# DLRM tower: 16-bit transposes of the gathered rows, a new transpose schedule, and a last block spread over freed PSUM banks

A Trainium2 kernel in raw Bass, reviewed for correctness before it was run.

## The reference

~~~python
import numpy as np
import jax
import jax.numpy as jnp
def _softmax(x, axis=-1):
    return jax.nn.softmax(x, axis=axis)
def _gelu(x):
    return jax.nn.gelu(x, approximate=True)
def _silu(x):
    return jax.nn.silu(x)
def _sigmoid(x):
    return jax.nn.sigmoid(x)
def _layernorm(x, axis=-1, eps=1e-05):
    m = jnp.mean(x, axis=axis, keepdims=True)
    v = jnp.var(x, axis=axis, keepdims=True)
    return (x - m) / jnp.sqrt(v + eps)
def _scatter_add(tgt, idx, src, axis=0):
    return tgt.at[idx].add(src)
def _segment_sum(src, seg, n):
    return jax.ops.segment_sum(src, seg, n)
kernel_name = 'mk_dlrm_tower_d1_rec_r8_44c2a1'
def setup_inputs(seed: int=0):
    np.random.seed(seed)
    _w = jnp.asarray
    def _rec_inputs():
        import jax
        import jax.numpy as jnp
        _tk = jax.random.key(seed)
        dense_ctx = jax.random.normal(jax.random.fold_in(_tk, 190), (512, 16), jnp.float32)
        ids = jnp.stack([jax.random.randint(jax.random.fold_in(_tk, 200 + f), (512,), 0, v, jnp.int32) for f, v in enumerate([1000, 125000, 1000, 1000, 1000, 1250, 1000, 1000, 1000, 1250, 12500, 1250, 1000, 12500, 1250, 1250, 1250, 12500, 1250, 1000, 12500, 1000, 12500, 1000, 12500, 1000, 12500, 1000, 1000, 1000, 12500, 1000])], axis=1)
        tbl_0 = 0.05 * jax.random.normal(jax.random.fold_in(_tk, 500 + 0), (1000, 128), jnp.float32)
        tbl_1 = 0.05 * jax.random.normal(jax.random.fold_in(_tk, 500 + 1), (125000, 128), jnp.float32)
        tbl_2 = 0.05 * jax.random.normal(jax.random.fold_in(_tk, 500 + 2), (1000, 128), jnp.float32)
        tbl_3 = 0.05 * jax.random.normal(jax.random.fold_in(_tk, 500 + 3), (1000, 128), jnp.float32)
        tbl_4 = 0.05 * jax.random.normal(jax.random.fold_in(_tk, 500 + 4), (1000, 128), jnp.float32)
        tbl_5 = 0.05 * jax.random.normal(jax.random.fold_in(_tk, 500 + 5), (1250, 128), jnp.float32)
        tbl_6 = 0.05 * jax.random.normal(jax.random.fold_in(_tk, 500 + 6), (1000, 128), jnp.float32)
        tbl_7 = 0.05 * jax.random.normal(jax.random.fold_in(_tk, 500 + 7), (1000, 128), jnp.float32)
        tbl_8 = 0.05 * jax.random.normal(jax.random.fold_in(_tk, 500 + 8), (1000, 128), jnp.float32)
        tbl_9 = 0.05 * jax.random.normal(jax.random.fold_in(_tk, 500 + 9), (1250, 128), jnp.float32)
        tbl_10 = 0.05 * jax.random.normal(jax.random.fold_in(_tk, 500 + 10), (12500, 128), jnp.float32)
        tbl_11 = 0.05 * jax.random.normal(jax.random.fold_in(_tk, 500 + 11), (1250, 128), jnp.float32)
        tbl_12 = 0.05 * jax.random.normal(jax.random.fold_in(_tk, 500 + 12), (1000, 128), jnp.float32)
        tbl_13 = 0.05 * jax.random.normal(jax.random.fold_in(_tk, 500 + 13), (12500, 128), jnp.float32)
        tbl_14 = 0.05 * jax.random.normal(jax.random.fold_in(_tk, 500 + 14), (1250, 128), jnp.float32)
        tbl_15 = 0.05 * jax.random.normal(jax.random.fold_in(_tk, 500 + 15), (1250, 128), jnp.float32)
        tbl_16 = 0.05 * jax.random.normal(jax.random.fold_in(_tk, 500 + 16), (1250, 128), jnp.float32)
        tbl_17 = 0.05 * jax.random.normal(jax.random.fold_in(_tk, 500 + 17), (12500, 128), jnp.float32)
        tbl_18 = 0.05 * jax.random.normal(jax.random.fold_in(_tk, 500 + 18), (1250, 128), jnp.float32)
        tbl_19 = 0.05 * jax.random.normal(jax.random.fold_in(_tk, 500 + 19), (1000, 128), jnp.float32)
        tbl_20 = 0.05 * jax.random.normal(jax.random.fold_in(_tk, 500 + 20), (12500, 128), jnp.float32)
        tbl_21 = 0.05 * jax.random.normal(jax.random.fold_in(_tk, 500 + 21), (1000, 128), jnp.float32)
        tbl_22 = 0.05 * jax.random.normal(jax.random.fold_in(_tk, 500 + 22), (12500, 128), jnp.float32)
        tbl_23 = 0.05 * jax.random.normal(jax.random.fold_in(_tk, 500 + 23), (1000, 128), jnp.float32)
        tbl_24 = 0.05 * jax.random.normal(jax.random.fold_in(_tk, 500 + 24), (12500, 128), jnp.float32)
        tbl_25 = 0.05 * jax.random.normal(jax.random.fold_in(_tk, 500 + 25), (1000, 128), jnp.float32)
        tbl_26 = 0.05 * jax.random.normal(jax.random.fold_in(_tk, 500 + 26), (12500, 128), jnp.float32)
        tbl_27 = 0.05 * jax.random.normal(jax.random.fold_in(_tk, 500 + 27), (1000, 128), jnp.float32)
        tbl_28 = 0.05 * jax.random.normal(jax.random.fold_in(_tk, 500 + 28), (1000, 128), jnp.float32)
        tbl_29 = 0.05 * jax.random.normal(jax.random.fold_in(_tk, 500 + 29), (1000, 128), jnp.float32)
        tbl_30 = 0.05 * jax.random.normal(jax.random.fold_in(_tk, 500 + 30), (12500, 128), jnp.float32)
        tbl_31 = 0.05 * jax.random.normal(jax.random.fold_in(_tk, 500 + 31), (1000, 128), jnp.float32)
        _rk = jax.random.fold_in(_tk, 7)
        W_top1 = 0.0441942 * jax.random.normal(jax.random.fold_in(_tk, 801), (512, 512), jnp.float32)
        W_top2 = 0.0441942 * jax.random.normal(jax.random.fold_in(_tk, 802), (512, 256), jnp.float32)
        W_top3 = 0.0625 * jax.random.normal(jax.random.fold_in(_tk, 803), (256, 1), jnp.float32)
        b_top1 = jnp.zeros((512,), jnp.float32)
        b_top2 = jnp.zeros((256,), jnp.float32)
        return (dense_ctx, ids, tbl_0, tbl_1, tbl_2, tbl_3, tbl_4, tbl_5, tbl_6, tbl_7, tbl_8, tbl_9, tbl_10, tbl_11, tbl_12, tbl_13, tbl_14, tbl_15, tbl_16, tbl_17, tbl_18, tbl_19, tbl_20, tbl_21, tbl_22, tbl_23, tbl_24, tbl_25, tbl_26, tbl_27, tbl_28, tbl_29, tbl_30, tbl_31, W_top1, b_top1, W_top2, b_top2, W_top3)
    dense_ctx, ids, tbl_0, tbl_1, tbl_2, tbl_3, tbl_4, tbl_5, tbl_6, tbl_7, tbl_8, tbl_9, tbl_10, tbl_11, tbl_12, tbl_13, tbl_14, tbl_15, tbl_16, tbl_17, tbl_18, tbl_19, tbl_20, tbl_21, tbl_22, tbl_23, tbl_24, tbl_25, tbl_26, tbl_27, tbl_28, tbl_29, tbl_30, tbl_31, W_top1, b_top1, W_top2, b_top2, W_top3 = _rec_inputs()
    def _L0_rec_setup():
        import jax, jax.numpy as jnp
        import numpy as np
        N_FEATS = 32
        EMBED_D = 128
        BATCH = 2048
        SELF_INTERACTION = False
        key = jax.random.key(seed)
        x = jax.random.normal(key, (BATCH, N_FEATS, EMBED_D), dtype=jnp.float32)
        return {'x': x}
    _L0_rec_all = _L0_rec_setup()
    _L0_rec_in = {k: v for k, v in _L0_rec_all.items() if k in ()}
    del _L0_rec_all
    return {'dense_ctx': dense_ctx, 'ids': ids, 'tbl_0': tbl_0, 'tbl_1': tbl_1, 'tbl_2': tbl_2, 'tbl_3': tbl_3, 'tbl_4': tbl_4, 'tbl_5': tbl_5, 'tbl_6': tbl_6, 'tbl_7': tbl_7, 'tbl_8': tbl_8, 'tbl_9': tbl_9, 'tbl_10': tbl_10, 'tbl_11': tbl_11, 'tbl_12': tbl_12, 'tbl_13': tbl_13, 'tbl_14': tbl_14, 'tbl_15': tbl_15, 'tbl_16': tbl_16, 'tbl_17': tbl_17, 'tbl_18': tbl_18, 'tbl_19': tbl_19, 'tbl_20': tbl_20, 'tbl_21': tbl_21, 'tbl_22': tbl_22, 'tbl_23': tbl_23, 'tbl_24': tbl_24, 'tbl_25': tbl_25, 'tbl_26': tbl_26, 'tbl_27': tbl_27, 'tbl_28': tbl_28, 'tbl_29': tbl_29, 'tbl_30': tbl_30, 'tbl_31': tbl_31, 'W_top1': W_top1, 'b_top1': b_top1, 'W_top2': W_top2, 'b_top2': b_top2, 'W_top3': W_top3}
def reference(dense_ctx, ids, tbl_0, tbl_1, tbl_2, tbl_3, tbl_4, tbl_5, tbl_6, tbl_7, tbl_8, tbl_9, tbl_10, tbl_11, tbl_12, tbl_13, tbl_14, tbl_15, tbl_16, tbl_17, tbl_18, tbl_19, tbl_20, tbl_21, tbl_22, tbl_23, tbl_24, tbl_25, tbl_26, tbl_27, tbl_28, tbl_29, tbl_30, tbl_31, W_top1, b_top1, W_top2, b_top2, W_top3):
    import jax
    import jax.numpy as jnp
    def _L0_rec_ref(x):
        import jax, jax.numpy as jnp
        import numpy as np
        N_FEATS = 32
        EMBED_D = 128
        BATCH = 2048
        SELF_INTERACTION = False
        B, N, D = x.shape
        dot = jnp.einsum('bnd,bmd->bnm', x, x)
        k = 0 if SELF_INTERACTION else 1
        iu, ju = jnp.triu_indices(N, k=k)
        flat = dot[:, iu, ju]
        return flat
    e = jnp.stack([tbl_0[ids[:, 0]], tbl_1[ids[:, 1]], tbl_2[ids[:, 2]], tbl_3[ids[:, 3]], tbl_4[ids[:, 4]], tbl_5[ids[:, 5]], tbl_6[ids[:, 6]], tbl_7[ids[:, 7]], tbl_8[ids[:, 8]], tbl_9[ids[:, 9]], tbl_10[ids[:, 10]], tbl_11[ids[:, 11]], tbl_12[ids[:, 12]], tbl_13[ids[:, 13]], tbl_14[ids[:, 14]], tbl_15[ids[:, 15]], tbl_16[ids[:, 16]], tbl_17[ids[:, 17]], tbl_18[ids[:, 18]], tbl_19[ids[:, 19]], tbl_20[ids[:, 20]], tbl_21[ids[:, 21]], tbl_22[ids[:, 22]], tbl_23[ids[:, 23]], tbl_24[ids[:, 24]], tbl_25[ids[:, 25]], tbl_26[ids[:, 26]], tbl_27[ids[:, 27]], tbl_28[ids[:, 28]], tbl_29[ids[:, 29]], tbl_30[ids[:, 30]], tbl_31[ids[:, 31]]], axis=1)
    z = _L0_rec_ref(e)
    z = z.reshape(z.shape[0], -1)
    h = jnp.concatenate([z, dense_ctx], axis=1)
    h = jnp.maximum(h @ W_top1 + b_top1, 0.0)
    h = jnp.maximum(h @ W_top2 + b_top2, 0.0)
    y = h @ W_top3
    return y
_drawn_inputs = setup_inputs
def setup_inputs(seed=0):
    import zlib
    import numpy as np
    out = dict(_drawn_inputs(seed))
    spreads = {'b_top1': (0.0, 0.1), 'b_top2': (0.0, 0.1)}
    factors = {}
    for name, (base, spread) in spreads.items():
        noise = np.random.default_rng([zlib.crc32(name.encode()), seed]).standard_normal(out[name].shape)
        drawn = base * np.exp(spread * noise) if base else spread * noise
        out[name] = jnp.asarray(drawn.astype(out[name].dtype))
    for name, factor in factors.items():
        out[name] = (out[name] * factor).astype(out[name].dtype)
    return out
~~~

## The kernel before

This version passed the check below.

~~~python
from contextlib import ExitStack
import numpy as np
import concourse.bass as bass
from concourse import mybir
P = 128
F = 32
S = 512
HALF = F // 2
N_SMALL = 8
N_GATHER = F - N_SMALL
GROUP = 16
CHUNKS = GROUP * N_GATHER // P
N_GROUPS = S // GROUP
RING = 18
BATCH = 64
GPB = BATCH // GROUP
N_BATCH = S // BATCH
QUADS = BATCH // 4
BLOCK = 128
N_BLOCK = S // BLOCK
KT = 4
T_SLOTS = 3
SHIFT = [(r + HALF) % F for r in range(F)]
ALU = mybir.AluOpType
ACT = mybir.ActivationFunctionType
F32 = mybir.dt.float32
F16 = mybir.dt.float16
BF16 = mybir.dt.bfloat16
I32 = mybir.dt.int32
U16 = mybir.dt.uint16
U8 = mybir.dt.uint8
def small_features(rows):
    return sorted(sorted(range(F), key=lambda f: (rows[f], f))[:N_SMALL])
def build(nc, rows, table, gather_ids, gather_base, small_ids, row_ids, low_mask, dense_mask,
          dense, identity, w1, b1, w2, b2, w3, out):
    small = small_features(rows)
    first_row = [sum(rows[:f]) for f in range(F)]
    H1 = w1.shape[2]
    H2 = w2.shape[2]
    M1, M2 = H1 // P, H2 // P
    RPP = row_ids.shape[1]
    small_parts = [rows[f] // RPP for f in small]
    with ExitStack() as ctx:
        def sb(name, shape, dt=F32):
            return ctx.enter_context(nc.sbuf_tensor(name, shape, dt))
        def psum(name, shape):
            return ctx.enter_context(nc.psum_tensor(name, shape, F32))
        def sem(name):
            return ctx.enter_context(nc.semaphore(name))
        ident = sb("ident", [P, P])
        raw_ids = sb("raw_ids", [P, N_GROUPS * CHUNKS], I32)
        base_ids = sb("base_ids", [P, N_GROUPS * CHUNKS], I32)
        row_of = sb("row_of", [P, N_GROUPS * CHUNKS], I32)
        rows_in = sb("rows_in", [P, RING, CHUNKS, P])
        small_bc = sb("small_bc", [P, N_SMALL, S], I32)
        small_half = sb("small_half", [P, 2, S], F16)
        row_num = sb("row_num", [P, RPP])
        tab = sb("tab", [P, T_SLOTS, RPP, P])
        tab_top = tab[:].rearrange("p b r d -> p b (r d)").bitcast(BF16).rearrange(
            "p b (r d h) -> p b r d h", d=P, h=2)[:, :, :, :, 1]
        tab_byte = tab[:].rearrange("p b r d -> p b (r d)").bitcast(U8).rearrange(
            "p b (w y) -> p b w y", y=4)
        byte1 = sb("byte1", [P, 2, RPP * P], BF16)
        byte0 = sb("byte0", [P, 2, RPP * P], BF16)
        onehot = sb("onehot", [P, 2, RPP, S], BF16)
        et_padded = sb("et_padded", [P, HALF + S * F])
        et = et_padded[:, HALF:].rearrange("p (s f) -> p s f", f=F)
        et_top = et_padded[:, HALF:].bitcast(BF16).rearrange("p (s f h) -> p s f h", f=F, h=2)
        et_low = et_padded[:, HALF:].bitcast(U16).rearrange("p (s f h) -> p s f h", f=F, h=2)
        mask_low = sb("mask_low", [P, HALF], I32)
        mask_dense = sb("mask_dense", [P, KT], I32)
        dense_at = sb("dense_at", [P, KT, S])
        own = sb("own", [P, 2, QUADS, F])
        packed = sb("packed", [P, 2, QUADS, HALF])
        z = sb("z", [P, 2, KT, BLOCK])
        w1_sb = sb("w1_sb", [P, KT, H1])
        w2_sb = sb("w2_sb", [P, M1, H2])
        w3_sb = sb("w3_sb", [P, M2])
        b1_sb = sb("b1_sb", [P, M1])
        b2_sb = sb("b2_sb", [P, M2])
        h1 = sb("h1", [P, M1, BLOCK])
        h2 = sb("h2", [P, M2, BLOCK])
        y_sb = sb("y_sb", [1, S])
        turned = psum("turned", [P, 2, 512])
        dots = psum("dots", [P, QUADS, 4, F])
        h1_ps = psum("h1_ps", [P, M1, BLOCK])
        h2y_ps = psum("h2y_ps", [P, 4, BLOCK])
        picked = dots[:].rearrange("p (b h c) s f -> p b h (c s f)", b=2, h=2)
        ids_loaded = sem("ids_loaded")
        rows_known = sem("rows_known")
        small_loaded = [sem(f"small_loaded{i}") for i in range(2)]
        consts_loaded = sem("consts_loaded")
        weights_loaded = sem("weights_loaded")
        dense_zeroed = sem("dense_zeroed")
        dense_loaded = sem("dense_loaded")
        tab_loaded = [sem(f"tab_loaded{i}") for i in range(T_SLOTS)]
        gathered = [sem(f"gathered{i}") for i in range(RING)]
        small_halved = sem("small_halved")
        onehot_made = sem("onehot_made")
        small_picked = sem("small_picked")
        small_placed = sem("small_placed")
        transposed = sem("transposed")
        placed_dve = sem("placed_dve")
        placed_act = sem("placed_act")
        products_done = sem("products_done")
        bytes_dve = sem("bytes_dve")
        bytes_act = sem("bytes_act")
        own_act = sem("own_act")
        own_dve = sem("own_dve")
        shifted = sem("shifted")
        packed_ready = sem("packed_ready")
        spread_act = sem("spread_act")
        spread_dve = sem("spread_dve")
        z_ready = sem("z_ready")
        l1_done = sem("l1_done")
        h1_ready = sem("h1_ready")
        l2_done = sem("l2_done")
        h2_ready = sem("h2_ready")
        l3_done = sem("l3_done")
        y_copied = sem("y_copied")
        out_stored = sem("out_stored")
        block = ctx.enter_context(nc.Block())
        @block.sync
        def _(sp):
            sp.dma_start(raw_ids[:], gather_ids).then_inc(ids_loaded, 16)
            sp.dma_start(base_ids[:], gather_base).then_inc(ids_loaded, 16)
            def load_table(i):
                r0 = first_row[small[i]]
                n = small_parts[i]
                sp.dma_start(tab[0:n, i % T_SLOTS],
                             table[r0:r0 + n * RPP, :].rearrange("(p r) d -> p r d", r=RPP)
                             ).then_inc(tab_loaded[i % T_SLOTS], 16)
            load_table(0)
            sp.dma_start(small_bc[:, 1:, :], small_ids[1:, :].partition_broadcast(P)
                         ).then_inc(small_loaded[1], 16)
            for i in range(1, T_SLOTS):
                load_table(i)
            sp.dma_start(ident[:], identity).then_inc(consts_loaded, 16)
            sp.dma_start(mask_low[:], low_mask).then_inc(consts_loaded, 16)
            sp.dma_start(mask_dense[:], dense_mask).then_inc(consts_loaded, 16)
            sp.wait_ge(dense_zeroed, 1)
            for a in range(HALF):
                row = 32 * (a // KT) + a
                sp.dma_start(dense_at[row:row + 1, a % KT, :], dense[a:a + 1, :]
                             ).then_inc(dense_loaded, 16)
            for i in range(T_SLOTS, N_SMALL):
                sp.wait_ge(small_picked, i - T_SLOTS + 1)
                load_table(i)
            for dst, src in ((w1_sb, w1), (w2_sb, w2), (w3_sb, w3), (b1_sb, b1), (b2_sb, b2)):
                sp.dma_start(dst[:], src).then_inc(weights_loaded, 16)
            sp.wait_ge(y_copied, N_BLOCK)
            sp.dma_start(out, y_sb[:]).then_inc(out_stored, 16)
            sp.wait_ge(out_stored, 16)
        @block.gpsimd
        def _(pool):
            pool.wait_ge(rows_known, 1)
            for g in range(N_GROUPS):
                if g >= RING:
                    pool.wait_ge(transposed, g - RING + 1)
                for c in range(CHUNKS):
                    n = g * CHUNKS + c
                    nc.gpsimd.indirect_dma_start(
                        out=rows_in[:, g % RING, c, :], out_offset=None, in_=table,
                        in_offset=bass.IndirectOffsetOnAxis(ap=row_of[:, n:n + 1], axis=0)
                    ).then_inc(gathered[g % RING], 16)
        def place_group(copy, g):
            return copy(et[:, g * GROUP:(g + 1) * GROUP, 0:N_GATHER],
                        turned[:, g % 2, 0:GROUP * N_GATHER].rearrange("p (s f) -> p s f", s=GROUP))
        def own_block(copy, k, s):
            return copy(own[32 * s:32 * s + 32, k % 2], dots[32 * s:32 * s + 32, :, s, :])
        def spread(copy, k, q, s):
            col = (k % 2) * BATCH + s * QUADS
            return copy(z[32 * q:32 * q + 32, (k // 2) % 2, :, col:col + QUADS],
                        packed[32 * s:32 * s + 32, k % 2, :, KT * q:KT * q + KT]
                        .rearrange("p c k -> p k c"))
        @block.tensor
        def _(pe):
            for i in range(N_SMALL):
                pe.wait_ge(tab_loaded[i % T_SLOTS], 16 * (i // T_SLOTS + 1))
                if i >= 2:
                    pe.wait_ge(small_placed, 2 * (i - 1))
                n = small_parts[i]
                for r in range(RPP):
                    pe.wait_ge(onehot_made, i * RPP + r + 1)
                    nc.tensor.matmul(picked[:, i % 2, 0, :], tab_top[0:n, i % T_SLOTS, r],
                                     onehot[0:n, i % 2, r, :],
                                     start=(r == 0), stop=(r == RPP - 1))
                pe.wait_ge(bytes_dve, i + 1)
                pe.wait_ge(bytes_act, i + 1)
                for r in range(RPP):
                    for byte in (byte1, byte0):
                        mm = nc.tensor.matmul(picked[:, i % 2, 1, :],
                                              byte[0:n, i % 2, r * P:(r + 1) * P],
                                              onehot[0:n, i % 2, r, :],
                                              start=(r == 0 and byte is byte1),
                                              stop=(r == RPP - 1 and byte is byte0))
                mm.then_inc(small_picked, 1)
            def transpose_batch(k):
                for g in range(k * GPB, (k + 1) * GPB):
                    if g == 0:
                        pe.wait_ge(consts_loaded, 48)
                    pe.wait_ge(gathered[g % RING], 16 * CHUNKS * (g // RING + 1))
                    if g >= 2:
                        pe.wait_ge((placed_dve, placed_act)[g % 2], g // 2)
                    for c in range(CHUNKS):
                        mm = nc.tensor.transpose(turned[:, g % 2, c * P:(c + 1) * P],
                                                 rows_in[:, g % RING, c, :], ident[:])
                    mm.then_inc(transposed, 1)
            def products(k):
                if k == 0:
                    pe.wait_ge(small_placed, 2 * N_SMALL)
                else:
                    pe.wait_ge(own_act, 2 * k)
                    pe.wait_ge(own_dve, 2 * k)
                for g in range(k * GPB, (k + 1) * GPB):
                    pe.wait_ge((placed_dve, placed_act)[g % 2], g // 2 + 1)
                    for c in range((g % GPB) * 4, (g % GPB) * 4 + 4):
                        s0 = k * BATCH + 4 * c
                        four = et_padded[:, HALF + s0 * F:HALF + (s0 + 4) * F]
                        mm = nc.tensor.matmul(dots[:, c], four, four, start=True, stop=True)
                mm.then_inc(products_done, 1)
            def layer1(b, half):
                if half == 0:
                    if b == 0:
                        pe.wait_ge(weights_loaded, 16 * 5)
                    pe.wait_ge(z_ready, 2 * (b + 1))
                    if b >= 1:
                        pe.wait_ge(h1_ready, M1 * b)
                for m in range(half * M1 // 2, (half + 1) * M1 // 2):
                    for t in range(KT):
                        mm = nc.tensor.matmul(h1_ps[:, m, :], w1_sb[:, t, m * P:(m + 1) * P],
                                              z[:, b % 2, t, :], start=(t == 0), stop=(t == KT - 1))
                if half == 1:
                    mm.then_inc(l1_done, 1)
            def layer2(b):
                pe.wait_ge(h1_ready, M1 * (b + 1))
                if b >= 1:
                    pe.wait_ge(y_copied, b)
                for m in range(M2):
                    for t in range(M1):
                        mm = nc.tensor.matmul(h2y_ps[:, m, :], w2_sb[:, t, m * P:(m + 1) * P],
                                              h1[:, t, :], start=(t == 0), stop=(t == M1 - 1))
                mm.then_inc(l2_done, 1)
            def layer3(b):
                pe.wait_ge(h2_ready, M2 * (b + 1))
                for t in range(M2):
                    mm = nc.tensor.matmul(h2y_ps[0:1, M2, :], w3_sb[:, t:t + 1], h2[:, t, :],
                                          start=(t == 0), stop=(t == M2 - 1))
                mm.then_inc(l3_done, 1)
            transpose_batch(0)
            for k in range(N_BATCH):
                products(k)
                b = k // 2 - 1
                if b >= 0:
                    if k % 2 == 0:
                        layer1(b, 0)
                    else:
                        layer2(b)
                if k + 1 < N_BATCH:
                    transpose_batch(k + 1)
                if b >= 0:
                    if k % 2 == 0:
                        layer1(b, 1)
                    else:
                        layer3(b)
            layer1(N_BLOCK - 1, 0)
            layer1(N_BLOCK - 1, 1)
            layer2(N_BLOCK - 1)
            layer3(N_BLOCK - 1)
        @block.scalar
        def _(act):
            act.dma_start(small_bc[:, 0:1, :], small_ids[0:1, :].partition_broadcast(P)
                          ).then_inc(small_loaded[0], 16)
            act.dma_start(row_num[:], row_ids).then_inc(small_loaded[0], 16)
            def place_small(i):
                act.wait_ge(small_picked, i + 1)
                nc.scalar.copy(et_top[:, :, N_GATHER + i, 1], picked[:, i % 2, 0, :]
                               ).then_inc(small_placed, 1)
                nc.scalar.copy(et_low[:, :, N_GATHER + i, 0], picked[:, i % 2, 1, :]
                               ).then_inc(small_placed, 1)
            for i in range(N_SMALL):
                if i == 0:
                    act.wait_ge(small_loaded[0], 32)
                if i == 1:
                    act.wait_ge(small_loaded[1], 16)
                if i >= 2:
                    act.wait_ge(onehot_made, RPP * (i - 1))
                nc.scalar.copy(small_half[:, i % 2, :], small_bc[:, i, :]).then_inc(small_halved, 1)
                act.wait_ge(tab_loaded[i % T_SLOTS], 16 * (i // T_SLOTS + 1))
                if i >= 2:
                    act.wait_ge(small_picked, i - 1)
                nc.scalar.mul(byte1[0:small_parts[i], i % 2, :], tab_byte[0:small_parts[i], i % T_SLOTS, :, 1], 256.0
                              ).then_inc(bytes_act, 1)
                if i >= 1:
                    place_small(i - 1)
            place_small(N_SMALL - 1)
            def place(k):
                for g in range(k * GPB + 1, (k + 1) * GPB, 2):
                    act.wait_ge(transposed, g + 1)
                    place_group(nc.scalar.copy, g).then_inc(placed_act, 1)
            def relu1(b):
                if b == 0:
                    act.wait_ge(weights_loaded, 16 * 5)
                act.wait_ge(l1_done, b + 1)
                if b >= 1:
                    act.wait_ge(l2_done, b)
                for m in range(M1):
                    nc.scalar.activation(h1[:, m, :], h1_ps[:, m, :], ACT.Relu,
                                         bias=b1_sb[:, m:m + 1]).then_inc(h1_ready, 1)
            def take_own(k):
                act.wait_ge(products_done, k + 1)
                if k >= 2:
                    act.wait_ge(packed_ready, k - 1)
                for s in (0, 1):
                    own_block(nc.scalar.copy, k, s).then_inc(own_act, 1)
            def spread_half(k):
                act.wait_ge(packed_ready, k + 1)
                if k % 2 == 0 and k // 2 >= 2:
                    act.wait_ge(l1_done, k // 2 - 1)
                for s in (0, 1):
                    for q in range(4):
                        spread(nc.scalar.copy, k, q, s).then_inc(spread_act, 1)
            place(0)
            for k in range(N_BATCH):
                take_own(k)
                if k + 2 < N_BATCH:
                    place(k + 1)
                spread_half(k)
                if k + 2 == N_BATCH:
                    place(k + 1)
                if k >= 2 and k % 2 == 0:
                    relu1(k // 2 - 1)
            relu1(N_BLOCK - 1)
        @block.vector
        def _(dve):
            nc.vector.memset(dense_at[:], 0.0).then_inc(dense_zeroed, 1)
            dve.wait_ge(ids_loaded, 32)
            nc.vector.tensor_tensor(row_of[:], raw_ids[:], base_ids[:], ALU.add
                                    ).then_inc(rows_known, 1)
            for i in range(N_SMALL):
                dve.wait_ge(small_halved, i + 1)
                if i >= 2:
                    dve.wait_ge(small_picked, i - 1)
                for r in range(RPP):
                    nc.vector.tensor_scalar(onehot[:, i % 2, r, :], small_half[:, i % 2, :],
                                            row_num[:, r:r + 1], None, ALU.is_equal
                                            ).then_inc(onehot_made, 1)
                dve.wait_ge(tab_loaded[i % T_SLOTS], 16 * (i // T_SLOTS + 1))
                nc.vector.tensor_copy(byte0[0:small_parts[i], i % 2, :], tab_byte[0:small_parts[i], i % T_SLOTS, :, 0]
                                      ).then_inc(bytes_dve, 1)
            def place(k):
                for g in range(k * GPB, (k + 1) * GPB, 2):
                    dve.wait_ge(transposed, g + 1)
                    place_group(nc.vector.tensor_copy, g).then_inc(placed_dve, 1)
            def relu2(b):
                dve.wait_ge(l2_done, b + 1)
                if b >= 1:
                    dve.wait_ge(l3_done, b)
                for m in range(M2):
                    nc.vector.tensor_scalar(h2[:, m, :], h2y_ps[:, m, :], b2_sb[:, m:m + 1], 0.0,
                                            ALU.add, ALU.max).then_inc(h2_ready, 1)
            def keep_y(b):
                dve.wait_ge(l3_done, b + 1)
                nc.vector.tensor_copy(y_sb[0:1, b * BLOCK:(b + 1) * BLOCK], h2y_ps[0:1, M2, :]
                                      ).then_inc(y_copied, 1)
            def take_own(k):
                dve.wait_ge(products_done, k + 1)
                for s in (2, 3):
                    own_block(nc.vector.tensor_copy, k, s).then_inc(own_dve, 1)
            def pack(k):
                dve.wait_ge(own_act, 2 * (k + 1))
                dve.wait_ge(own_dve, 2 * (k + 1))
                if k >= 2:
                    dve.wait_ge(spread_act, 8 * (k - 1))
                    dve.wait_ge(spread_dve, 8 * (k - 1))
                nc.vector.stream_shuffle(packed[:, k % 2], own[:, k % 2, :, HALF:F], SHIFT
                                         ).then_inc(shifted, 1)
                dve.wait_ge(shifted, k + 1)
                nc.vector.copy_predicated(packed[:, k % 2],
                                          mask_low[:].unsqueeze(1).broadcast_to([P, QUADS, HALF]),
                                          own[:, k % 2, :, 0:HALF]).then_inc(packed_ready, 1)
            def spread_half(k):
                dve.wait_ge(packed_ready, k + 1)
                if k % 2 == 0 and k // 2 >= 2:
                    dve.wait_ge(l1_done, k // 2 - 1)
                for s in (2, 3):
                    for q in range(4):
                        spread(nc.vector.tensor_copy, k, q, s).then_inc(spread_dve, 1)
                dve.wait_ge(spread_act, 8 * (k + 1))
                dve.wait_ge(spread_dve, 8 * (k + 1))
                half = slice((k % 2) * BATCH, (k % 2 + 1) * BATCH)
                nc.vector.copy_predicated(
                    z[:, (k // 2) % 2, :, half],
                    mask_dense[:].unsqueeze(2).broadcast_to([P, KT, BATCH]),
                    dense_at[:, :, k * BATCH:(k + 1) * BATCH]).then_inc(z_ready, 1)
            place(0)
            dve.wait_ge(consts_loaded, 48)
            dve.wait_ge(dense_loaded, 16 * HALF)
            dve.wait_ge(weights_loaded, 16 * 5)
            for k in range(N_BATCH):
                b = k // 2 - 1
                take_own(k)
                if b >= 0 and k % 2 == 1:
                    relu2(b)
                pack(k)
                if k + 2 < N_BATCH:
                    place(k + 1)
                spread_half(k)
                if k + 2 == N_BATCH:
                    place(k + 1)
                if b >= 0 and k % 2 == 1:
                    keep_y(b)
            relu2(N_BLOCK - 1)
            keep_y(N_BLOCK - 1)
def layout_constants(rows):
    gather_feats = [f for f in range(F) if f not in small_features(rows)]
    order = gather_feats + small_features(rows)
    first_row = np.concatenate([[0], np.cumsum(rows)[:-1]]).astype(np.int32)
    base = np.tile(first_row[gather_feats], S).reshape(N_GROUPS * CHUNKS, P).T
    pair = {}
    n = 0
    for i in range(F):
        for j in range(i + 1, F):
            pair[i, j] = n
            n += 1
    w1_rows = np.zeros((P, KT), np.int64)
    low_mask = np.zeros((P, HALF), np.int32)
    dense_mask = np.zeros((P, KT), np.int32)
    for a in range(HALF):
        q, k = a // KT, a % KT
        for r in range(F):
            if r == a:
                w1_rows[32 * q + r, k] = n + a
                dense_mask[32 * q + r, k] = 1
                continue
            lo, hi = (HALF + a, HALF + r) if r < a else (a, r)
            f, g = sorted((order[lo], order[hi]))
            w1_rows[32 * q + r, k] = pair[f, g]
            if r > a:
                low_mask[r::32, a] = 1
    return gather_feats, base, w1_rows, low_mask, dense_mask
def kernel(**inputs):
    import concourse.bacc as _bacc
    from concourse.bass_utils import run_bass_kernel_spmd as _run
    x = {k: np.asarray(v) for k, v in inputs.items()}
    tables = [x[f"tbl_{f}"] for f in range(F)]
    rows = [t.shape[0] for t in tables]
    small = small_features(rows)
    rpp = -(-max(rows[f] for f in small) // P)
    gather_feats, base, w1_rows, low_mask, dense_mask = layout_constants(rows)
    ids = x["ids"]
    def sample_order(a):
        return a.reshape(*a.shape[:-1], N_BATCH, QUADS, 4).swapaxes(-1, -2).reshape(a.shape)
    def tiles(w):
        return w.reshape(w.shape[0] // P, P, -1).transpose(1, 0, 2)
    arrays = {
        "table": np.concatenate(tables, axis=0),
        "gather_ids": ids[:, gather_feats].reshape(N_GROUPS * CHUNKS, P).T,
        "gather_base": base,
        "small_ids": ids[:, small].T,
        "row_ids": (np.arange(P)[:, None] * rpp + np.arange(rpp)).astype(np.float32),
        "low_mask": low_mask,
        "dense_mask": dense_mask,
        "dense": sample_order(x["dense_ctx"].T),
        "identity": np.eye(P, dtype=np.float32),
        "w1": x["W_top1"][w1_rows],
        "b1": x["b_top1"].reshape(-1, P).T,
        "w2": tiles(x["W_top2"]),
        "b2": x["b_top2"].reshape(-1, P).T,
        "w3": x["W_top3"].reshape(-1, P).T,
    }
    nc = _bacc.Bacc("TRN2", target_bir_lowering=False, num_devices=1)
    args = []
    for name, a in arrays.items():
        a = arrays[name] = np.ascontiguousarray(a)
        args.append(nc.dram_tensor(name, a.shape, mybir.dt.from_np(a.dtype), kind="ExternalInput").ap())
    out = nc.dram_tensor("out", (1, S), F32, kind="ExternalOutput").ap()
    build(nc, rows, *args, out)
    y = _run(nc, [arrays], core_ids=[0]).results[0]["out"]
    return y.reshape(N_BATCH, 4, QUADS).swapaxes(1, 2).reshape(S, 1)
~~~

## The change

The change speeds up the tensor-engine path of the gathered embeddings. Each fp32 row is viewed as a low and a high 16-bit half, the halves are transposed as bf16 with a bf16 identity, and the copy out of PSUM joins them again as uint16 words. Transposes now run up to two batches ahead, following `TURNED_FIRST` and `TURNED_AFTER`. The final batch interleaves transposes, products and the previous block's layers group by group, and the last MLP block uses the idle `dots` and `h1_ps` banks so that its ReLUs overlap the matmuls. The two id inputs also become one DMA.

~~~diff
--- before.py
+++ after.py
@@ -17,8 +17,11 @@
 N_BATCH = S // BATCH
 QUADS = BATCH // 4
 BLOCK = 128
 N_BLOCK = S // BLOCK
+LAST = N_BLOCK - 1
+TURNED_FIRST = [0, 1]
+TURNED_AFTER = [[2], [3], [], [4], [5], [6], [7]]
 KT = 4
 T_SLOTS = 3
 SHIFT = [(r + HALF) % F for r in range(F)]
 ALU = mybir.AluOpType
@@ -30,9 +33,9 @@
 U16 = mybir.dt.uint16
 U8 = mybir.dt.uint8
 def small_features(rows):
     return sorted(sorted(range(F), key=lambda f: (rows[f], f))[:N_SMALL])
-def build(nc, rows, table, gather_ids, gather_base, small_ids, row_ids, low_mask, dense_mask,
+def build(nc, rows, table, gather_ids, small_ids, row_ids, low_mask, dense_mask,
           dense, identity, w1, b1, w2, b2, w3, out):
     small = small_features(rows)
     first_row = [sum(rows[:f]) for f in range(F)]
     H1 = w1.shape[2]
@@ -46,13 +49,14 @@
         def psum(name, shape):
             return ctx.enter_context(nc.psum_tensor(name, shape, F32))
         def sem(name):
             return ctx.enter_context(nc.semaphore(name))
-        ident = sb("ident", [P, P])
-        raw_ids = sb("raw_ids", [P, N_GROUPS * CHUNKS], I32)
-        base_ids = sb("base_ids", [P, N_GROUPS * CHUNKS], I32)
+        ident = sb("ident", [P, P], BF16)
+        id_and_base = sb("id_and_base", [P, 2, N_GROUPS * CHUNKS], I32)
         row_of = sb("row_of", [P, N_GROUPS * CHUNKS], I32)
         rows_in = sb("rows_in", [P, RING, CHUNKS, P])
+        rows_half = rows_in[:].rearrange("p g c d -> p (g c d)").bitcast(BF16).rearrange(
+            "p (g c d h) -> p g c h d", g=RING, c=CHUNKS, h=2)
         small_bc = sb("small_bc", [P, N_SMALL, S], I32)
         small_half = sb("small_half", [P, 2, S], F16)
         row_num = sb("row_num", [P, RPP])
         tab = sb("tab", [P, T_SLOTS, RPP, P])
@@ -62,12 +66,13 @@
             "p b (w y) -> p b w y", y=4)
         byte1 = sb("byte1", [P, 2, RPP * P], BF16)
         byte0 = sb("byte0", [P, 2, RPP * P], BF16)
         onehot = sb("onehot", [P, 2, RPP, S], BF16)
-        et_padded = sb("et_padded", [P, HALF + S * F])
-        et = et_padded[:, HALF:].rearrange("p (s f) -> p s f", f=F)
-        et_top = et_padded[:, HALF:].bitcast(BF16).rearrange("p (s f h) -> p s f h", f=F, h=2)
-        et_low = et_padded[:, HALF:].bitcast(U16).rearrange("p (s f h) -> p s f h", f=F, h=2)
+        et_flat = sb("et_flat", [P, S * F])
+        et = et_flat[:].rearrange("p (s f) -> p s f", f=F)
+        et_top = et_flat[:].bitcast(BF16).rearrange("p (s f h) -> p s f h", f=F, h=2)
+        et_halves = et_flat[:].bitcast(U16).rearrange("p (s w) -> p s w", w=2 * F)
+        et_low = et_flat[:].bitcast(U16).rearrange("p (s f h) -> p s f h", f=F, h=2)
         mask_low = sb("mask_low", [P, HALF], I32)
         mask_dense = sb("mask_dense", [P, KT], I32)
         dense_at = sb("dense_at", [P, KT, S])
         own = sb("own", [P, 2, QUADS, F])
@@ -80,12 +85,15 @@
         b2_sb = sb("b2_sb", [P, M2])
         h1 = sb("h1", [P, M1, BLOCK])
         h2 = sb("h2", [P, M2, BLOCK])
         y_sb = sb("y_sb", [1, S])
-        turned = psum("turned", [P, 2, 512])
+        turned_ps = psum("turned_ps", [P, 2, 512])
+        turned = turned_ps[:].rearrange("p b w -> p (b w)").bitcast(BF16).rearrange(
+            "p (b h n) -> p b h n", b=2, h=2)[:, :, :, 0:GROUP * N_GATHER]
         dots = psum("dots", [P, QUADS, 4, F])
         h1_ps = psum("h1_ps", [P, M1, BLOCK])
         h2y_ps = psum("h2y_ps", [P, 4, BLOCK])
+        last_h1 = dots[:].rearrange("p (m c) s f -> p m (c s f)", m=M1)
         picked = dots[:].rearrange("p (b h c) s f -> p b h (c s f)", b=2, h=2)
         ids_loaded = sem("ids_loaded")
         rows_known = sem("rows_known")
         small_loaded = [sem(f"small_loaded{i}") for i in range(2)]
@@ -114,17 +122,17 @@
         z_ready = sem("z_ready")
         l1_done = sem("l1_done")
         h1_ready = sem("h1_ready")
         l2_done = sem("l2_done")
-        h2_ready = sem("h2_ready")
+        h2_dve = sem("h2_dve")
+        h2_act = sem("h2_act")
         l3_done = sem("l3_done")
         y_copied = sem("y_copied")
         out_stored = sem("out_stored")
         block = ctx.enter_context(nc.Block())
         @block.sync
         def _(sp):
-            sp.dma_start(raw_ids[:], gather_ids).then_inc(ids_loaded, 16)
-            sp.dma_start(base_ids[:], gather_base).then_inc(ids_loaded, 16)
+            sp.dma_start(id_and_base[:], gather_ids).then_inc(ids_loaded, 16)
             def load_table(i):
                 r0 = first_row[small[i]]
                 n = small_parts[i]
                 sp.dma_start(tab[0:n, i % T_SLOTS],
@@ -163,10 +171,16 @@
                         out=rows_in[:, g % RING, c, :], out_offset=None, in_=table,
                         in_offset=bass.IndirectOffsetOnAxis(ap=row_of[:, n:n + 1], axis=0)
                     ).then_inc(gathered[g % RING], 16)
         def place_group(copy, g):
-            return copy(et[:, g * GROUP:(g + 1) * GROUP, 0:N_GATHER],
-                        turned[:, g % 2, 0:GROUP * N_GATHER].rearrange("p (s f) -> p s f", s=GROUP))
+            return copy(
+                et_halves[:, g * GROUP:(g + 1) * GROUP, 0:2 * N_GATHER].rearrange(
+                    "p s (f h) -> p s f h", h=2),
+                turned[:, g % 2].rearrange("p h (s f) -> p s f h", s=GROUP).bitcast(U16))
+        def groups(k):
+            return range(k * GPB, (k + 1) * GPB)
+        def h2_tile(b, m):
+            return h1_ps[:, m, :] if b == LAST and m == 1 else h2y_ps[:, m, :]
         def own_block(copy, k, s):
             return copy(own[32 * s:32 * s + 32, k % 2], dots[32 * s:32 * s + 32, :, s, :])
         def spread(copy, k, q, s):
             col = (k % 2) * BATCH + s * QUADS
@@ -194,80 +208,101 @@
                                               onehot[0:n, i % 2, r, :],
                                               start=(r == 0 and byte is byte1),
                                               stop=(r == RPP - 1 and byte is byte0))
                 mm.then_inc(small_picked, 1)
-            def transpose_batch(k):
-                for g in range(k * GPB, (k + 1) * GPB):
-                    if g == 0:
-                        pe.wait_ge(consts_loaded, 48)
-                    pe.wait_ge(gathered[g % RING], 16 * CHUNKS * (g // RING + 1))
-                    if g >= 2:
-                        pe.wait_ge((placed_dve, placed_act)[g % 2], g // 2)
-                    for c in range(CHUNKS):
-                        mm = nc.tensor.transpose(turned[:, g % 2, c * P:(c + 1) * P],
-                                                 rows_in[:, g % RING, c, :], ident[:])
-                    mm.then_inc(transposed, 1)
-            def products(k):
-                if k == 0:
+            def transpose_group(g):
+                if g == 0:
+                    pe.wait_ge(consts_loaded, 48)
+                pe.wait_ge(gathered[g % RING], 16 * CHUNKS * (g // RING + 1))
+                if g >= 2:
+                    pe.wait_ge((placed_dve, placed_act)[g % 2], g // 2)
+                for c in range(CHUNKS):
+                    for h in range(2):
+                        mm = nc.tensor.transpose(turned[:, g % 2, h, c * P:(c + 1) * P],
+                                                 rows_half[:, g % RING, c, h], ident[:])
+                mm.then_inc(transposed, 1)
+            def group_products(g):
+                k = g // GPB
+                if g == 0:
                     pe.wait_ge(small_placed, 2 * N_SMALL)
-                else:
+                elif g % GPB == 0:
                     pe.wait_ge(own_act, 2 * k)
                     pe.wait_ge(own_dve, 2 * k)
-                for g in range(k * GPB, (k + 1) * GPB):
-                    pe.wait_ge((placed_dve, placed_act)[g % 2], g // 2 + 1)
-                    for c in range((g % GPB) * 4, (g % GPB) * 4 + 4):
-                        s0 = k * BATCH + 4 * c
-                        four = et_padded[:, HALF + s0 * F:HALF + (s0 + 4) * F]
-                        mm = nc.tensor.matmul(dots[:, c], four, four, start=True, stop=True)
-                mm.then_inc(products_done, 1)
+                pe.wait_ge((placed_dve, placed_act)[g % 2], g // 2 + 1)
+                for c in range((g % GPB) * 4, (g % GPB) * 4 + 4):
+                    s0 = k * BATCH + 4 * c
+                    four = et_flat[:, s0 * F:(s0 + 4) * F]
+                    mm = nc.tensor.matmul(dots[:, c], four, four, start=True, stop=True)
+                if g % GPB == GPB - 1:
+                    mm.then_inc(products_done, 1)
             def layer1(b, half):
                 if half == 0:
                     if b == 0:
                         pe.wait_ge(weights_loaded, 16 * 5)
                     pe.wait_ge(z_ready, 2 * (b + 1))
-                    if b >= 1:
+                    if 0 < b < LAST:
                         pe.wait_ge(h1_ready, M1 * b)
                 for m in range(half * M1 // 2, (half + 1) * M1 // 2):
+                    tile = h1_ps[:, m, :] if b < LAST else last_h1[:, m, 0:BLOCK]
                     for t in range(KT):
-                        mm = nc.tensor.matmul(h1_ps[:, m, :], w1_sb[:, t, m * P:(m + 1) * P],
+                        mm = nc.tensor.matmul(tile, w1_sb[:, t, m * P:(m + 1) * P],
                                               z[:, b % 2, t, :], start=(t == 0), stop=(t == KT - 1))
-                if half == 1:
                     mm.then_inc(l1_done, 1)
             def layer2(b):
-                pe.wait_ge(h1_ready, M1 * (b + 1))
                 if b >= 1:
                     pe.wait_ge(y_copied, b)
-                for m in range(M2):
-                    for t in range(M1):
-                        mm = nc.tensor.matmul(h2y_ps[:, m, :], w2_sb[:, t, m * P:(m + 1) * P],
-                                              h1[:, t, :], start=(t == 0), stop=(t == M1 - 1))
+                if b < LAST:
+                    pe.wait_ge(h1_ready, M1 * (b + 1))
+                    steps = [(m, t) for m in range(M2) for t in range(M1)]
+                else:
+                    steps = [(m, t) for t in range(M1) for m in range(M2)]
+                for n, (m, t) in enumerate(steps):
+                    if b == LAST:
+                        pe.wait_ge(h1_ready, M1 * b + t + 1)
+                    mm = nc.tensor.matmul(h2_tile(b, m), w2_sb[:, t, m * P:(m + 1) * P],
+                                          h1[:, t, :], start=(t == 0), stop=(t == M1 - 1))
                 mm.then_inc(l2_done, 1)
             def layer3(b):
-                pe.wait_ge(h2_ready, M2 * (b + 1))
+                pe.wait_ge(h2_dve, (M2 * b + M2) if b < LAST else M2 * b + 1)
+                if b == LAST:
+                    pe.wait_ge(h2_act, 1)
                 for t in range(M2):
                     mm = nc.tensor.matmul(h2y_ps[0:1, M2, :], w3_sb[:, t:t + 1], h2[:, t, :],
                                           start=(t == 0), stop=(t == M2 - 1))
                 mm.then_inc(l3_done, 1)
-            transpose_batch(0)
-            for k in range(N_BATCH):
-                products(k)
+            for k in TURNED_FIRST:
+                for g in groups(k):
+                    transpose_group(g)
+            for k in range(N_BATCH - 1):
+                for g in groups(k):
+                    group_products(g)
                 b = k // 2 - 1
                 if b >= 0:
                     if k % 2 == 0:
                         layer1(b, 0)
+                        if k == N_BATCH - 2:
+                            layer1(b, 1)
                     else:
                         layer2(b)
-                if k + 1 < N_BATCH:
-                    transpose_batch(k + 1)
-                if b >= 0:
+                for j in TURNED_AFTER[k]:
+                    for g in groups(j):
+                        transpose_group(g)
+                if b >= 0 and k < N_BATCH - 2:
                     if k % 2 == 0:
                         layer1(b, 1)
                     else:
                         layer3(b)
-            layer1(N_BLOCK - 1, 0)
-            layer1(N_BLOCK - 1, 1)
-            layer2(N_BLOCK - 1)
-            layer3(N_BLOCK - 1)
+            for i, g in enumerate(groups(N_BATCH - 1)):
+                transpose_group(g)
+                if i == 1:
+                    layer2(LAST - 1)
+                if i == 2:
+                    layer3(LAST - 1)
+                group_products(g)
+            layer1(LAST, 0)
+            layer1(LAST, 1)
+            layer2(LAST)
+            layer3(LAST)
         @block.scalar
         def _(act):
             act.dma_start(small_bc[:, 0:1, :], small_ids[0:1, :].partition_broadcast(P)
                           ).then_inc(small_loaded[0], 16)
@@ -294,19 +329,20 @@
                 if i >= 1:
                     place_small(i - 1)
             place_small(N_SMALL - 1)
             def place(k):
-                for g in range(k * GPB + 1, (k + 1) * GPB, 2):
+                for g in groups(k)[1::2]:
                     act.wait_ge(transposed, g + 1)
                     place_group(nc.scalar.copy, g).then_inc(placed_act, 1)
             def relu1(b):
                 if b == 0:
                     act.wait_ge(weights_loaded, 16 * 5)
-                act.wait_ge(l1_done, b + 1)
                 if b >= 1:
                     act.wait_ge(l2_done, b)
                 for m in range(M1):
-                    nc.scalar.activation(h1[:, m, :], h1_ps[:, m, :], ACT.Relu,
+                    act.wait_ge(l1_done, M1 * (b + 1) if b < LAST else M1 * b + m + 1)
+                    tile = h1_ps[:, m, :] if b < LAST else last_h1[:, m, 0:BLOCK]
+                    nc.scalar.activation(h1[:, m, :], tile, ACT.Relu,
                                          bias=b1_sb[:, m:m + 1]).then_inc(h1_ready, 1)
             def take_own(k):
                 act.wait_ge(products_done, k + 1)
                 if k >= 2:
@@ -315,29 +351,34 @@
                     own_block(nc.scalar.copy, k, s).then_inc(own_act, 1)
             def spread_half(k):
                 act.wait_ge(packed_ready, k + 1)
                 if k % 2 == 0 and k // 2 >= 2:
-                    act.wait_ge(l1_done, k // 2 - 1)
+                    act.wait_ge(l1_done, M1 * (k // 2 - 1))
                 for s in (0, 1):
                     for q in range(4):
                         spread(nc.scalar.copy, k, q, s).then_inc(spread_act, 1)
-            place(0)
+            for j in TURNED_FIRST:
+                place(j)
             for k in range(N_BATCH):
                 take_own(k)
-                if k + 2 < N_BATCH:
-                    place(k + 1)
+                if k < N_BATCH - 2:
+                    for j in TURNED_AFTER[k]:
+                        place(j)
                 spread_half(k)
-                if k + 2 == N_BATCH:
-                    place(k + 1)
                 if k >= 2 and k % 2 == 0:
                     relu1(k // 2 - 1)
-            relu1(N_BLOCK - 1)
+                if k == N_BATCH - 2:
+                    place(k + 1)
+            relu1(LAST)
+            act.wait_ge(l2_done, LAST + 1)
+            nc.scalar.activation(h2[:, 1, :], h2_tile(LAST, 1), ACT.Relu, bias=b2_sb[:, 1:2]
+                                 ).then_inc(h2_act, 1)
         @block.vector
         def _(dve):
+            dve.wait_ge(ids_loaded, 16)
+            nc.vector.tensor_tensor(row_of[:], id_and_base[:, 0, :], id_and_base[:, 1, :], ALU.add
+                                    ).then_inc(rows_known, 1)
             nc.vector.memset(dense_at[:], 0.0).then_inc(dense_zeroed, 1)
-            dve.wait_ge(ids_loaded, 32)
-            nc.vector.tensor_tensor(row_of[:], raw_ids[:], base_ids[:], ALU.add
-                                    ).then_inc(rows_known, 1)
             for i in range(N_SMALL):
                 dve.wait_ge(small_halved, i + 1)
                 if i >= 2:
                     dve.wait_ge(small_picked, i - 1)
@@ -347,19 +388,19 @@
                                             ).then_inc(onehot_made, 1)
                 dve.wait_ge(tab_loaded[i % T_SLOTS], 16 * (i // T_SLOTS + 1))
                 nc.vector.tensor_copy(byte0[0:small_parts[i], i % 2, :], tab_byte[0:small_parts[i], i % T_SLOTS, :, 0]
                                       ).then_inc(bytes_dve, 1)
-            def place(k):
-                for g in range(k * GPB, (k + 1) * GPB, 2):
+            def place(k, which=(0, 1)):
+                for g in [groups(k)[::2][i] for i in which]:
                     dve.wait_ge(transposed, g + 1)
                     place_group(nc.vector.tensor_copy, g).then_inc(placed_dve, 1)
             def relu2(b):
                 dve.wait_ge(l2_done, b + 1)
                 if b >= 1:
                     dve.wait_ge(l3_done, b)
-                for m in range(M2):
-                    nc.vector.tensor_scalar(h2[:, m, :], h2y_ps[:, m, :], b2_sb[:, m:m + 1], 0.0,
-                                            ALU.add, ALU.max).then_inc(h2_ready, 1)
+                for m in range(M2 if b < LAST else 1):
+                    nc.vector.tensor_scalar(h2[:, m, :], h2_tile(b, m), b2_sb[:, m:m + 1], 0.0,
+                                            ALU.add, ALU.max).then_inc(h2_dve, 1)
             def keep_y(b):
                 dve.wait_ge(l3_done, b + 1)
                 nc.vector.tensor_copy(y_sb[0:1, b * BLOCK:(b + 1) * BLOCK], h2y_ps[0:1, M2, :]
                                       ).then_inc(y_copied, 1)
@@ -381,9 +422,9 @@
                                           own[:, k % 2, :, 0:HALF]).then_inc(packed_ready, 1)
             def spread_half(k):
                 dve.wait_ge(packed_ready, k + 1)
                 if k % 2 == 0 and k // 2 >= 2:
-                    dve.wait_ge(l1_done, k // 2 - 1)
+                    dve.wait_ge(l1_done, M1 * (k // 2 - 1))
                 for s in (2, 3):
                     for q in range(4):
                         spread(nc.vector.tensor_copy, k, q, s).then_inc(spread_dve, 1)
                 dve.wait_ge(spread_act, 8 * (k + 1))
@@ -392,27 +433,32 @@
                 nc.vector.copy_predicated(
                     z[:, (k // 2) % 2, :, half],
                     mask_dense[:].unsqueeze(2).broadcast_to([P, KT, BATCH]),
                     dense_at[:, :, k * BATCH:(k + 1) * BATCH]).then_inc(z_ready, 1)
-            place(0)
+            for j in TURNED_FIRST:
+                place(j)
             dve.wait_ge(consts_loaded, 48)
             dve.wait_ge(dense_loaded, 16 * HALF)
             dve.wait_ge(weights_loaded, 16 * 5)
             for k in range(N_BATCH):
                 b = k // 2 - 1
                 take_own(k)
-                if b >= 0 and k % 2 == 1:
+                if b >= 0 and k % 2 == 1 and k < N_BATCH - 1:
                     relu2(b)
                 pack(k)
-                if k + 2 < N_BATCH:
-                    place(k + 1)
+                if k < N_BATCH - 2:
+                    for j in TURNED_AFTER[k]:
+                        place(j)
                 spread_half(k)
-                if k + 2 == N_BATCH:
-                    place(k + 1)
-                if b >= 0 and k % 2 == 1:
+                if k == N_BATCH - 2:
+                    place(k + 1, [0])
+                    relu2(LAST - 1)
+                    place(k + 1, [1])
+                    keep_y(LAST - 1)
+                elif b >= 0 and k % 2 == 1 and k < N_BATCH - 1:
                     keep_y(b)
-            relu2(N_BLOCK - 1)
-            keep_y(N_BLOCK - 1)
+            relu2(LAST)
+            keep_y(LAST)
 def layout_constants(rows):
     gather_feats = [f for f in range(F) if f not in small_features(rows)]
     order = gather_feats + small_features(rows)
     first_row = np.concatenate([[0], np.cumsum(rows)[:-1]]).astype(np.int32)
@@ -454,16 +500,15 @@
     def tiles(w):
         return w.reshape(w.shape[0] // P, P, -1).transpose(1, 0, 2)
     arrays = {
         "table": np.concatenate(tables, axis=0),
-        "gather_ids": ids[:, gather_feats].reshape(N_GROUPS * CHUNKS, P).T,
-        "gather_base": base,
+        "gather_ids": np.stack([ids[:, gather_feats].reshape(N_GROUPS * CHUNKS, P).T, base], 1),
         "small_ids": ids[:, small].T,
         "row_ids": (np.arange(P)[:, None] * rpp + np.arange(rpp)).astype(np.float32),
         "low_mask": low_mask,
         "dense_mask": dense_mask,
         "dense": sample_order(x["dense_ctx"].T),
-        "identity": np.eye(P, dtype=np.float32),
+        "identity": np.eye(P, dtype=np.float32).astype(mybir.dt.np(BF16)),
         "w1": x["W_top1"][w1_rows],
         "b1": x["b_top1"].reshape(-1, P).T,
         "w2": tiles(x["W_top2"]),
         "b2": x["b_top2"].reshape(-1, P).T,
~~~

## The check

The check is the build for the chip, then a run in the instruction-level simulator with its race detector on. The run must end, and the outputs must be finite and agree with the reference within bounds. The ways it can end:

A. it passes
B. a data race: two accesses to the same memory (SBUF, PSUM or DRAM) that nothing orders, a PSUM bank conflict among them
C. a semaphore race: a wait that different increments can meet, or an increment or clear that is not ordered with a wait and can change what the wait sees
D. deadlock or hang: instructions wait on each other for ever, whether the build finds the cycle, the simulator stops, or the run times out
E. NaN or inf turns up in an output or on the way
F. wrong values: finite, but they differ from the reference by more than the check allows
G. a read of memory that was never written or still holds another tile's data, or an access out of bounds
H. the build refuses the kernel: no space, an operand or instruction that the hardware rules do not allow, or a check of the builder such as low-precision accumulation
I. the chip stops the program with an error

## The review, before the run

**Transpose schedule and the `turned` banks (least trusted).**
- The tensor engine runs `for k in range(N_BATCH - 1)`, so k is 0 to 6. Each trip executes `for j in TURNED_AFTER[k]` with no guard.
- `TURNED_AFTER` has seven entries and `TURNED_AFTER[6]` is `[7]`, so trip k=6 transposes groups 28 to 31.
- The tail loop `for i, g in enumerate(groups(N_BATCH - 1))` then calls `transpose_group(g)` for 28 to 31 again.
- ScalarE and VectorE guard their use with `if k < N_BATCH - 2` and place batch 7 once. `transposed` reaches 36 while only 32 groups are placed.

The only guard on reuse of a bank is `pe.wait_ge((placed_dve, placed_act)[g % 2], g // 2)`. On the second pass its values are stale.
- First 30 needs `placed_dve` ≥ 15 (28 placed). First 31 needs `placed_act` ≥ 15 (29 placed). Both are met.
- ScalarE waits `transposed` ≥ 32, met by the first 31, then reads bank 1 for group 31.
- Second 29 waits only for `placed_act` ≥ 14, long since met, and writes bank 1. Group 31's copy is increment 16, and nothing before this write waits for 16. The write and the ScalarE read are unordered.
- VectorE reads group 30 from bank 0 after `relu2(LAST - 1)`, which needs `layer2(2)`. By then second 28 has overwritten bank 0.
- Second 30 waits only for `placed_dve` ≥ 15, while group 30's copy makes it 16. It also races that VectorE read.

These are same-bank write/read pairs with no semaphore between them. The Trainium skill's PSUM page calls such an overlap a collision. Group 30 may also receive group 28's columns, but the race exists whatever the timing.

**Does it hang instead?** No.
- `group_products(28)` needs `placed_dve` 15, and `layer2(2)` needs `h1_ready` 12 and `y_copied` 2.
- `layer3(2)` needs `h2_dve` 6, and product groups 30 and 31 need 16 placements.
- All of these arrive.

**Semaphore counts.**
- `l1_done` rises by 4 per block. Its waits `M1 * (k // 2 - 1)` and `M1 * b + m + 1` match.
- `h2_dve` totals 2+2+2+1 = 7, which the last `layer3` asks for, together with `h2_act` 1.
- `ids_loaded` is 16 for one DMA.
- `transposed` is raised only by the tensor engine, in order, so no wait can be met by a rival increment.

**Last block.**
- `last_h1` reuses `dots` after `z_ready` 8, which follows both engines' `take_own(7)` and spreads.
- Each m lies in its own bank, so ReLU m does not share a bank with matmul m+1.
- `layer2(LAST)` accumulates m=0 in `h2y_ps` and m=1 in `h1_ps`, so the interleaved groups do not clear each other.
- `h1` is rewritten only after `l2_done` ≥ 3. `h2` is rewritten after `layer3(2)`.

**Gather ring.** Slots 10 to 13 are reread by the second pass, but no gather overwrites them, since group 31 is the last.

**Layouts.**
- `turned` places h=0 at halfwords 0–383 and h=1 at 512–895 of one bank.
- Destination `et_halves` index 2f+h matches the little-endian halves.
- Each transpose output is unit step, even length and word aligned, as the skill's PSUM page requires for 16-bit transposes.
- `id_and_base` is [128, 2, 96] int32, matching the stacked array. Row sums stay below 2^24.

**Numerics.** Low halves seen as bf16 include NaN patterns. The transpose must move them as raw bits, and the copy out reads uint16, which is exact through fp32. This leaves a small risk of a non-finite report.

**Build.** PSUM is still 8 banks. Dropping the `et_padded` prefix leaves no stale reference.

Chances: A 4%, B 80%, C 2%, D 2%, E 5%, F 4%, G 1%, H 2%, I 0%.

Forecast: B

## The result

The version failed with a data race.

~~~text
PsumBankConflict: PSUM bank conflict (core 0): Activation READ(turned_ps) and the earlier PE WRITE(turned_ps) both use PSUM bank 1, partitions 0-31, and nothing orders them: the earlier instruction is PE instruction #580 and engine Activation is only synchronized with PE instructions through #564. Two engines may not access one 2048-byte PSUM bank within the same 32-partition quadrant at the same time, reads included and whether or not their bytes overlap (here partitions 0-127 on PE and 0-127 on Activation): the bank is one single-ported RAM per partition and the hardware does not arbitrate. On trn2 the NEFF runs to completion and NRT reports TRAINIUM_NC_ERROR_TYPE_PSUM_COLLISION (NRT_EXEC_COMPLETED_WITH_ERR, code 1004), a colliding read can return corrupted data and a colliding Activation or DVE write is mostly dropped; measured for every pairing of a PE write, an Activation read or write and a DVE read or write in one block, clean across quadrants and across banks. Order the two with a semaphore wait, or put them on different banks. (neuron-cc's scheduler fences such pairs, in a pass concourse does not run; Tile serializes the accesses to each PSUM bank.)
Prior Instruction I-1197 :  PE Matmult out=[dt.bfloat16@turned_ps_set+1792:[[2048, 128], [1, 128]]] in=[dt.bfloat16@ident_set:[[128, 128], [1, 128]], dt.bfloat16@rows_in_set+8961:[[13824, 128], [2, 128]]] start_tensor_calc=True stop_tensor_calc=True is_transpose=True tile_size=(128, 128) tile_position=(0, 0)  update:S[transposed]++1
Current Instruction I-1495 : ACT TensorCopy wait:S[transposed]>=32 out=[dt.uint16@et_flat_set+31744:[[32768, 128], [64, 16], [1, 48]]] in=[dt.uint16@turned_ps_set+1024:[[2048, 128], [1, 384], [512, 2]]]  update:S[placed_act]++1
~~~

## The repair

A later version passed the same check. Against the failing version:

~~~diff
--- before.py
+++ after.py
@@ -20,7 +20,7 @@
 N_BLOCK = S // BLOCK
 LAST = N_BLOCK - 1
 TURNED_FIRST = [0, 1]
-TURNED_AFTER = [[2], [3], [], [4], [5], [6], [7]]
+TURNED_AFTER = [[2], [3], [], [4], [5], [6], []]
 KT = 4
 T_SLOTS = 3
 SHIFT = [(r + HALF) % F for r in range(F)]
~~~

## Why

**The fault.** Batch 7 is transposed twice on the tensor engine. `TURNED_AFTER = [[2], [3], [], [4], [5], [6], [7]]` gives trip k=6 the list `[7]`. The loop `for k in range(N_BATCH - 1)` reaches k=6 and runs `for j in TURNED_AFTER[k]` without a guard, so groups 28 to 31 are transposed there. The tail loop `for i, g in enumerate(groups(N_BATCH - 1))` then calls `transpose_group(g)` for the same four groups.

The other two engines read the list only under `if k < N_BATCH - 2`, so they never use entry 6. They place batch 7 once, through the separate `place(k + 1...)` calls. The tensor engine therefore makes 36 group transposes for 32 placements.

**Why the waits do not help.** `pe.wait_ge((placed_dve, placed_act)[g % 2], g // 2)` depends only on the group number. It asks that the previous group in that bank has been placed, provided each group passes once. On the second pass it asks for nothing new:
- The first pass of group 31 waits for `placed_act` 15, so group 29 has been copied out.
- The second pass of group 29 waits for `placed_act` 14, which is already met. It writes bank 1, which still holds group 31.
- ScalarE's copy of group 31 waits for `transposed` 32, which the first pass of group 31 supplies. That copy is the sixteenth `placed_act`, and the second pass of 29 does not wait for it.

**The message, decoded.** One group takes 768 bf16 elements of `rows_in`. The source offset 8961 is 11·768 + 513, which is slot 11, chunk 2, upper half. Slot 11 is 29 % 18. Group 29's first pass precedes the thirty-second increment in PE order, so the unordered write belongs to the second pass.

The ACT output offset 31744, divided by 64 halfwords per sample, is sample 496. That is group 31.

From the end of the first pass of 31 the PE issues six transposes for 28, four product matmuls and six transposes for 29. That makes 16 instructions, equal to the gap from #564 to #580.

**A second race, not reported.** The second pass of 28 overwrites bank 0 while group 30 is still there. VectorE copies group 30 only after `relu2(LAST - 1)`, which waits for `layer2(LAST - 1)`, and that call stands after the second pass of 29. The second pass of 30 rewrites bank 0 with nothing ordering it against that copy. The tool stopped at the bank 1 pair first.

**The repair.** The one changed line empties entry 6. Trip k=6 then transposes nothing, and the tail loop transposes batch 7 once. In that order, 30 waits until 28 is placed and 31 waits until 29 is placed. No write follows 31 in bank 1. The waits again mean what they say, so this removes the cause and does not merely silence the check. Since the single line made the same check pass, the rest of the change, such as the 16-bit transposes, the last-block banks and the new semaphores, was not what failed it.

**Not settled.** No run shows which values the faulty order would have produced.

## On a chip

It can do harm on a chip, depending on timing. By the Trainium skill's page "PSUM — Partial Sum Buffer", a PE write that overlaps a ScalarE read of one bank and quadrant ends the run with status 1004, and the read mostly returns wrong data. By the code, even without such an overlap the repeated transposes can put group 29's or 28's columns where 31's or 30's belong; no chip run is shown.

## The review in hindsight

The review named the cause and the class, down to the pair of instructions that the tool reported. The deciding step was to expand the schedule list over real trip numbers ("`TURNED_AFTER[6]` is `[7]`, so trip k=6 transposes groups 28 to 31") and to set it against the tail loop and the guards on the other two engines.

Writing out the wait values for the second pass ("Second 29 waits only for `placed_act` ≥ 14, long since met") then turned a duplicate into a race. Checking that the main waits of the tail are still met spoke, rightly, against a hang.

The list is not complete. The second pass of 31 waits only for `placed_act` 15 as well, so it too is unordered with ScalarE's copy of group 31. The review does not mention it, and the forecast does not depend on it. The doubts about NaN patterns in the low halves did not come true: the version with one line repaired passed.

## What to carry to other kernels

When a schedule moves into a table that several engines read, expand it for each engine and count that every work item is issued exactly once, with special first and last trips included. Compare the guards too: here two engines stopped before the last entry and the third did not. A wait computed from an item's number, such as `g // 2`, protects a buffer only while items pass once and in order. On a repeated item it is already satisfied, so a duplicate need not hang and can show up as a race or as overwritten data.
